# A change to a kernel

A Trainium2 kernel in raw Bass. Each change is traced through the code before it is run; then its result is given, and at the end why.

## The inputs

From the reference program:

~~~python
kernel_name = 'mk_seq_preln_d1_jaxref_r8_72e79f'
~~~

The reference program's inputs, by name, type and shape:

~~~text
L0_attn_x: float32 [2, 1024, 128]
L0_attn_W_attn: float32 [128, 384]
L0_attn_b_attn: float32 [384]
L0_attn_W_proj: float32 [128, 128]
L0_attn_b_proj: float32 [128]
L0_ffn_Wg: float32 [8, 128]
L0_ffn_W1: float32 [8, 512, 128]
L0_ffn_b1: float32 [8, 512]
L0_ffn_Wo: float32 [128, 256]
L0_ffn_bo: float32 [128]
~~~

## The kernel

This version passes the check below. Parts that the changes do not touch are left out, as marked.

~~~python
import concourse.bass as bass
from concourse import mybir
from contextlib import ExitStack
F32 = mybir.dt.float32
F32R = mybir.dt.float32r
U32 = mybir.dt.uint32
ALU = mybir.AluOpType
ACT = mybir.ActivationFunctionType
AX = mybir.AxisListType
P = 128
B, T, C = 2, 1024, 128
H, DH = 16, 8
WIN, POOLED, LEVELS = 64, 8, 4
NB = T // WIN
GH = 4
NG = H // GH
UNITS = B * NG
LK = LEVELS * POOLED
TT = T // P
SLOTS = 3
HR = GH * DH
SR = SLOTS * HR
E, HID = 8, 256
TOPK = 2
LN_EPS, GATE_EPS = 1e-5, 1e-9
QSCALE = 1.0 / float(DH) ** 0.5
PAD = WIN
C_IDENT = 0
C_BAND = C_IDENT + P
C_PADMASK = C_BAND + WIN
C_POOLW = C_PADMASK + NB * LK
C_DEN = C_POOLW + 1
C_IOTA = C_DEN + GH * DH
C_ONES = C_IOTA + E
C_SPREAD = C_ONES + P
C_SEL = C_SPREAD + P
C_HEAD = C_SEL + 2
C_COLS = C_HEAD + GH
def shape_constants(np):
    c = np.zeros((P, C_COLS), np.float32)
    c[:, C_IDENT:C_IDENT + P] = np.eye(P)
    key, qry = np.arange(P)[:, None], np.arange(WIN)[None, :]
    c[:, C_BAND:C_BAND + WIN] = np.where((key > qry) & (key <= qry + WIN), np.finfo(np.float32).max, 0.0)
    blk, lev = np.arange(NB)[:, None, None], np.arange(LEVELS)[None, :, None]
    real = np.broadcast_to(blk >= 2 ** lev, (NB, LEVELS, POOLED)).reshape(-1)
    c[:, C_PADMASK:C_PADMASK + NB * LK] = real
    weight = POOLED * 2.0 ** ((np.arange(P) % LK) // POOLED)
    c[:, C_POOLW] = weight
    for j in range(GH):
        c[j * LK:(j + 1) * LK, C_DEN + j * DH:C_DEN + (j + 1) * DH] = weight[:LK, None]
    c[:, C_IOTA:C_IOTA + E] = np.arange(E)
    c[0:2, C_ONES:C_ONES + P] = 1.0
    c[0:H, C_SPREAD:C_SPREAD + C] = np.arange(C)[None, :] // DH == np.arange(H)[:, None]
    c[0, C_SEL], c[1, C_SEL + 1] = 1.0, 1.0
    for r in range(SR + 2 * GH):
        c[r, C_HEAD + r % GH] = 1.0
    return c
GENERAL = {"bias", "xT", "qk", "kp", "v", "pv", "guard", "shiftT", "spread", "proj", "w1", "w2", "x2T", "gatelog", "hidT", "y"}
ACT_LAST = {"v", "hidT"}
ACT_FIRST = {"xT", "qk", "w1", "x2T"}
LAG = 3
GUARD_AT = [3, 2, 2, 5, 2, 2, 2]
HEADS_AT = [0, 1, 1, 3, 1, 1, 1]
SPU = 2 + NB // 2
def schedule():
    s = [("stat", 0, 0), ("stat", 0, 1), ("apply", 0, 0), ("apply", 0, 1), ("weights",), ("xT", 0, 0), ("xT", 0, 1), ("bias",), ("constants",)]
    s += [("qk", 0, t, n) for n in range(2) for t in range(2)] + [("v", 0, 0), ("pool", 0), ("kp", 0), ("v", 0, 1), ("weight columns",), ("heads", 0)]
    s += [("guard", 0, m) for m in range(4)] + [("shift", 0), ("shiftT", 0), ("pv", 0), ("heads", 1)]
    unmasked, local, norms = [], [], []
    def mask():
        s.append(("mask",) + unmasked.pop(0))
    def attend():
        u, k = local.pop(0)
        s.append(("out", u, k))
        if k % 4 == 1 and norms:
            s.append(norms.pop(0))
        if k % 4 == 3:
            norms.append(("norm", u, k // 4))
    beside = {
        0: {0: [("stat", 1, 0)], 1: [("apply", 1, 0)], 2: [("stat", 1, 1)], 3: [("apply", 1, 1)]},
        1: {6: [("xT", 1, 0)], 8: [("xT", 1, 1)]},
        2: {0: [("pool", 1)], 3: [("kp", 1)], 5: [("qk", 1, 0, 0)], 6: [("qk", 1, 1, 0)], 7: [("qk", 1, 0, 1)], 8: [("qk", 1, 1, 1)]},
        3: {7: [("v", 1, 0)], 8: [("v", 1, 1)]},
        4: {5: [("rden", 0)], 6: [("spread", 0, 0), ("spread", 0, 1)], 8: [("proj", 0, 0), ("proj", 0, 1)]},
        5: {1: [("stat2", 0, 0)], 3: [("apply2", 0, 0), ("stat2", 0, 1)], 5: [("x2T", 0, 0), ("apply2", 0, 1)], 7: [("x2T", 0, 1)]},
        6: {8: [("w2",)], 9: [("gatelog", 0)]},
        7: {0: [("gate", 0, 0)], 1: [("gate", 0, 1)], 3: [("gate", 0, 2)], 5: [("gate", 0, 3)]}}
    for i in range(E):
        beside[UNITS - 1].setdefault(i + 1, []).append(("w1", i))
    for u in range(UNITS):
        for i in range(SPU):
            s.append(("score", u, i))
            if unmasked:
                mask()
            if i >= 2:
                local.append((u, i - 2))
                unmasked.append((u, i - 2))
            if len(local) > LAG:
                attend()
            s += beside.get(u, {}).get(i, [])
            if 0 < u < UNITS - 1 and i == HEADS_AT[u]:
                s.append(("heads", u + 1))
            if u + 1 < UNITS:
                first = GUARD_AT[u]
                if first <= i < first + 4:
                    s.append(("guard", u + 1, i - first))
                if i == first + 3:
                    s.append(("shift", u + 1))
                if i == min(first + 5, SPU - 1):
                    s.append(("shiftT", u + 1))
        if u % NG == NG - 1:
            mask()
            if u == NG - 1:
                s.append(("pv", 1))
            while local:
                attend()
            s += norms
            norms.clear()
    beside = {(0, 6): [("rden", 1)], (1, 4): [("spread", 1, 0)], (1, 6): [("spread", 1, 1)], (2, 2): [("proj", 1, 0)], (2, 4): [("proj", 1, 1)],
              (2, 6): [("stat2", 1, 0)], (3, 0): [("apply2", 1, 0)], (3, 2): [("stat2", 1, 1)], (3, 6): [("apply2", 1, 1)],
              (4, 0): [("x2T", 1, 0)], (4, 4): [("x2T", 1, 1)], (5, 0): [("gatelog", 1)],
              (5, 4): [("gate", 1, 0)], (6, 0): [("gate", 1, 1)], (6, 4): [("gate", 1, 2)], (7, 0): [("gate", 1, 3)]}
    for t in range(B * TT):
        for e in range(E):
            s.append(("hidden", t, e))
            s += beside.get((t, e), [])
            if t and e == 4:
                s.append(("hidT", t - 1))
            if t and e == 6:
                s.append(("y", t - 1))
    return s + [("hidT", B * TT - 1), ("y", B * TT - 1)]
SCHEDULE = schedule()
GEN = [s for s in SCHEDULE if s[0] in GENERAL]
GEN_AT = {s: n for n, s in enumerate(GEN)}
GEN_BANKS = 3
SCORE_BANKS = 3
HID_BANKS = 5
P_RING = 5
SIG_RING = 3
TMP_RING = 5
STAGES = 4
LN_TILES = TT // 2
def build(nc, x_d, wattn_d, battn_d, wproj_d, bproj_d, wg_d, w1_d, b1_d, wo_d, bo_d, const_d, out_d):
    ctx = ExitStack()
    with ctx:
        def sb(name, shape, dt=F32):
            return ctx.enter_context(nc.sbuf_tensor(name, shape, dt))
        def sem(name):
            return ctx.enter_context(nc.semaphore(name))
        const = sb("const", [P, C_COLS])
        ident = const[:, C_IDENT:C_IDENT + P]
        band = const[:, C_BAND:C_BAND + WIN]
        rows2 = sb("rows2", [2, NB * LK + P], F32R)
        bv2 = sb("bv2", [2, C], F32R)
        bv_raw = sb("bv_raw", [2, C])
# ... lines 156 to 177 left out
        xpool = sb("xpool", [P, NB, LEVELS, POOLED])
        xpool_hi = sb("xpool_hi", [P, NB, LK], F32R)
        xpool_lo = sb("xpool_lo", [P, NB, LK], F32R)
        arena = sb("arena", [P, 4, T], F32R)
        q_hi, q_lo, k_hi, k_lo = (arena[:, n, :] for n in range(4))
        kpool = sb("kpool", [P, NB * LK])
        kpool_hi = sb("kpool_hi", [P, NB * LK], F32R)
        kpool_lo = sb("kpool_lo", [P, NB * LK], F32R)
        vwin = sb("vwin", [P, NB, C])
        vpool = sb("vpool", [P, NB, NG, WIN])
        qst = [sb(f"qst{i}", [P, T], F32R) for i in range(2)]
        qmk = [sb(f"qmk{i}", [P, GH, T], F32R) for i in range(2)]
        kst = [sb(f"kst{i}", [P, PAD + T], F32R) for i in range(2)]
        pks = sb("pks", [SR, NB * LK], F32R)
        pkm = [sb(f"pkm{i}", [P, NB, GH, LK], F32R) for i in range(2)]
        vaug = [sb(f"vaug{i}", [P, NB // 2, GH, WIN]) for i in range(2)]
        work = sb("work", [P, P_RING * 512 + 2 * NB * WIN])
# ... lines 195 to 226 left out
        ring = [work[:, i * HID:(i + 1) * HID] for i in range(SIG_RING + TMP_RING + 4)]
# ... lines 228 to 232 left out
        bank = [ctx.enter_context(nc.psum_tensor(f"bank{i}", [P, 512], F32)) for i in range(8)]
        def gen_bank(step):
            return bank[5 + GEN_AT[step] % GEN_BANKS]
# ... lines 236 to 242 left out
        zero_ready = sem("zero_ready")
# ... lines 244 to 254 left out
        qmk_in = [sem(f"qmk_in{i}") for i in range(2)]
        pkm_ready = sem("pkm_ready")
        shift_in = [sem(f"shift_in{i}") for i in range(2)]
        pks_in = sem("pks_in")
# ... lines 259 to 264 left out
        def wait_gen_done(eng, step):
            kind = step[0] in ACT_LAST
            n = sum((s[0] in ACT_LAST) == kind for s in GEN[:GEN_AT[step] + 1])
            eng.wait_ge(gen_act if kind else gen_dve, n)
        def wait_gen_full(eng, step):
            eng.wait_ge(gen_full, GEN_AT[step] + 1)
        def wait_gen_hi(eng, step):
            eng.wait_ge(gen_hi, sum(s[0] in ACT_FIRST for s in GEN[:GEN_AT[step] + 1]))
        def wait_unit_loads(eng, u, *sems):
            for pair, n in sems:
                eng.wait_ge(pair[u % 2], 16 * n * (u // 2 + 1))
        QST, KST, QMK, SHIFT = (qst_in, 3), (kst_in, 3), (qmk_in, 4), (shift_in, 2)
        block = ctx.enter_context(nc.Block())
        @block.sync
        def _(sp):
            xv = x_d.rearrange("b (t p) c -> b p t c", p=P)
            sp.dma_start(xres[:, 0:TT // 2, :], xv[0, :, 0:TT // 2, :]).then_inc(x_in[0], 16)
            sp.dma_start(xres[:, TT // 2:TT, :], xv[0, :, TT // 2:TT, :]).then_inc(x_in[1], 16)
            sp.dma_start(const[:, :], const_d).then_inc(const_in, 16)
            sp.dma_start(xres[:, TT:2 * TT, :], xv[1]).then_inc(x_in[2], 16)
            sp.dma_start(wproj[:, :], wproj_d).then_inc(late_in, 16)
            sp.dma_start(bproj_b[:, :], bproj_d.partition_broadcast(P)).then_inc(late_in, 16)
            sp.dma_start(bo_b[:, :], bo_d.partition_broadcast(P)).then_inc(late_in, 16)
            sp.dma_start(wo_raw[:, :], wo_d).then_inc(late_in, 16)
            sp.dma_start(wg_raw[:, :], wg_d).then_inc(late_in, 16)
            def move(dst, src):
                return sp.dma_start(dst.bitcast(F32), src.bitcast(F32))
            def load_w1(n):
                sp.dma_start(w1_stage[n % STAGES], w1_d[n].rearrange("(t p) c -> p t c", p=P)).then_inc(w1_in[n % STAGES], 16)
            def load_queries(u):
                b, g, s = u // NG, u % NG, u % 2
                rows = slice(g * HR, (g + 1) * HR)
                wait_gen_done(sp, ("qk", b, 0, 1))
                if u >= 2:
                    sp.wait_ge(score_full, (u - 2) * SPU + 2)
                for n, src in enumerate((q_hi, q_hi, q_lo)):
                    move(qst[s][n * HR:(n + 1) * HR, :], src[rows, :]).then_inc(qst_in[s], 16)
            def load_pooled(u):
                b, g, s = u // NG, u % NG, u % 2
                rows = slice(g * HR, (g + 1) * HR)
                if u:
                    sp.wait_ge(pkm_ready, u)
                wait_gen_done(sp, ("kp", b))
                for n, src in enumerate((kpool_hi, kpool_lo, kpool_hi)):
                    move(pks[n * HR:(n + 1) * HR, :], src[rows, :]).then_inc(pks_in, 16)
            def load_stacks(u):
                load_queries(u)
                load_pooled(u)
            def load_keys(u):
                g, s = u % NG, u % 2
                rows = slice(g * HR, (g + 1) * HR)
                wait_gen_done(sp, ("qk", u // NG, 1, 1))
                if u >= 2:
                    sp.wait_ge(score_full, (u - 1) * SPU)
                for n, src in enumerate((k_hi, k_lo, k_hi)):
                    move(kst[s][n * HR:(n + 1) * HR, PAD:], src[rows, :]).then_inc(kst_in[s], 16)
            def load_head_queries(u):
                s = u % 2
                wait_unit_loads(sp, u, QST)
                if u < 2:
                    sp.wait_ge(zero_ready, 2 * u + 2)
                for j in range(GH):
                    move(qmk[s][j:SR:GH, j, :], qst[s][j:SR:GH, :]).then_inc(qmk_in[s], 16)
            def load_local(u):
                load_keys(u)
                load_head_queries(u)
            def load_shift(u):
                s = u % 2
                wait_gen_done(sp, ("shiftT", u))
                move(qmk[s][SR:SR + 2, :, :], nshiftT[:, :]).then_inc(shift_in[s], 16)
                move(qst[s][SR:SR + 2 * GH, :], nshiftT[:, :]).then_inc(shift_in[s], 16)
            def load_denominators(b):
                sp.wait_ge(norm_done, 2 * NG * (b + 1))
                sp.dma_start(dcomp[:, :], denom[0:P:DH, :]).then_inc(den_in, 16)
            def load_reciprocals(b):
                sp.wait_ge(rden_ready, b + 1)
                sp.dma_start(rden, dcomp[:, :]).then_inc(rden_in, 16)
            load_queries(0)
            load_keys(0)
            load_pooled(0)
            load_head_queries(0)
            load_stacks(1)
            for u in range(UNITS):
                load_shift(u)
                if u == NG - 2:
                    load_local(u + 1)
                elif u == NG - 1:
                    load_stacks(u + 1)
                    load_local(u + 1)
                    load_stacks(u + 2)
                elif u + 1 < UNITS:
                    if u == NG:
                        load_denominators(0)
                    load_local(u + 1)
                    if u == NG:
                        load_reciprocals(0)
                    if u + 2 < UNITS:
                        load_stacks(u + 2)
                if u + 2 == UNITS:
                    wait_gen_full(sp, ("pv", 1))
                    wait_gen_full(sp, ("x2T", 0, 1))
                    for i in range(STAGES):
                        load_w1(i)
            for n in range(STAGES, E):
                wait_gen_done(sp, ("w1", n - STAGES))
                load_w1(n)
            load_denominators(1)
            load_reciprocals(1)
            for t in range(B * TT):
                wait_gen_done(sp, ("y", t))
                sp.dma_start(out_d[t // TT, (t % TT) * P:(t % TT + 1) * P, :], yout[t % 2][:, :]).then_inc(out_sent[t % 2], 16)
            for i in range(2):
                sp.wait_ge(out_sent[i], 16 * B * TT // 2)
        @block.gpsimd
        def _(gp):
            steps = [0]
            def then(ins):
                steps[0] += 1
                ins.then_inc(pool_step, 1)
                gp.wait_ge(pool_step, steps[0])
            then(gp.memset(nhalf[:, :], -0.5))
            def rstd_of(n):
                cols = slice(LN_TILES * (n % 2), LN_TILES * (n % 2 + 1))
                gp.wait_ge(veps_ready, n + 1)
                gp.tensor_tensor(rstd[:, cols], veps[:, cols], nhalf[:, cols], ALU.pow).then_inc(rstd_ready, 1)
            def add_bproj(b):
                gp.wait_ge(xn_ready, 2 * (b + 1))
                gp.wait_ge(late_in, 80)
                gp.tensor_tensor(xres[:, b * TT:(b + 1) * TT, :], xres[:, b * TT:(b + 1) * TT, :],
                                 bproj_b[:, :].unsqueeze(1).broadcast_to([P, TT, C]), ALU.add).then_inc(xb_ready, 1)
            def values_of(hu):
                u, h = hu // 2, hu % 2
                b, g = u // NG, u % NG
                if hu == 0 or hu == UNITS:
                    for n in range(2):
                        wait_gen_done(gp, ("v", b, n))
# ... lines 401 to 407 left out
            def blank_keys(i):
                then(gp.memset(kst[i][:, 0:PAD].bitcast(F32), 0.0))
                gp.memset(kst[i][SR:SR + 2, :].bitcast(F32), 1.0).then_inc(zero_ready, 1)
                gp.wait_ge(zero_ready, 2 * i + 1)
            def blank_queries(i):
                gp.memset(qmk[i][:, :, :].bitcast(F32), 0.0).then_inc(zero_ready, 1)
                gp.wait_ge(zero_ready, 2 * i + 2)
# ... lines 415 to 431 left out
            def fix_w1(n):
                st = w1_stage[n % STAGES]
                wait_gen_done(gp, ("bias",))
                gp.wait_ge(w1_in[n % STAGES], 16 * (n // STAGES + 1))
                then(gp.tensor_tensor(st[:, :, 0:C - 1], st[:, :, 0:C - 1], st[:, :, C - 1:C].broadcast_to([P, 4, C - 1]), ALU.subtract))
                gp.tensor_copy(st[:, :, C - 1:C], b1_col[:, 4 * n:4 * n + 4].unsqueeze(2)).then_inc(w1_fixed, 1)
            adds = 0
            for step in SCHEDULE:
                if step[0] == "norm":
                    hu = 2 * step[1] + step[2]
                    if hu + 2 < 2 * UNITS and hu + 2 != UNITS and hu + 2 != UNITS + 1:
                        values_of(hu + 2)
                elif step[0] in ("stat", "stat2") and step[1:] != (0, 0) and step != ("stat", 0, 1) or step == ("stat2", 0, 0):
                    rstd_of(n_ln)
                    n_ln += 1
                elif step == ("apply", 1, 1):
                    add_bproj(1)
                elif step == ("v", 1, 1):
                    values_of(UNITS)
                    values_of(UNITS + 1)
                elif step[0] == "w2":
                    gp.wait_ge(late_in, 80)
                    then(gp.tensor_tensor(wg_raw[:, 0:C - 1], wg_raw[:, 0:C - 1], wg_raw[:, C - 1:C].broadcast_to([E, C - 1]), ALU.subtract))
                    then(gp.memset(wg_raw[:, C - 1:C], 0.0))
                    for n in range(STAGES):
                        fix_w1(n)
                elif step[0] == "w1" and step[1] >= STAGES:
                    fix_w1(step[1])
                elif step[0] == "hidden" and step[2] > 0:
                    _, t, e = step
                    gp.wait_ge(hid_done, t * E + e + 1)
# ... lines 463 to 467 left out
        def _(act):
# ... lines 469 to 473 left out
            for i in range(2):
                act.activation(pkm[i][SR:SR + 2 * GH, :, :, :],
                               const[SR:SR + 2 * GH, C_HEAD:C_HEAD + GH].unsqueeze(1).unsqueeze(3).broadcast_to([2 * GH, NB, GH, LK]),
                               ACT.Copy).then_inc(heads_ready, 1)
            sc = lo = hn = 0
            for step in SCHEDULE:
                kind = step[0]
                if kind == "xT":
                    _, b, n = step
                    wait_gen_full(act, step)
                    if b:
                        wait_gen_full(act, ("pv", 0))
                    act.activation(xT_hi[:, PAD + 512 * n:PAD + 512 * (n + 1)], gen_bank(step)[:, :], ACT.Copy).then_inc(gen_hi, 1)
                elif kind == "qk":
                    _, b, t, n = step
                    wait_gen_full(act, step)
                    if b == 0:
                        wait_gen_done(act, ("bias",))
                    if b:
                        wait_unit_loads(act, NG - 1, QST, KST)
                        wait_unit_loads(act, NG - 2, QST, KST)
                    act.activation(arena[:, 2 * t, 512 * n:512 * (n + 1)], gen_bank(step)[:, :], ACT.Identity,
                                   bias=bias_col[:, t:t + 1]).then_inc(gen_hi, 1)
                elif kind == "v":
                    _, b, n = step
                    wait_gen_full(act, step)
                    if b:
                        act.wait_ge(vaug_ready, UNITS)
                    full = gen_bank(step)[:, :].rearrange("p (w c) -> p w c", w=4)
                    act.activation(vwin[:, 8 * n + 1:8 * n + 8:2, :], full, ACT.Copy)
                    act.activation(vwin[WIN:P, 8 * n:8 * n + 7:2, :], full[0:WIN], ACT.Copy)
                    k = 4 if n == 0 else 3
                    act.activation(vwin[0:WIN, 8 * n + 2:8 * n + 2 * k + 1:2, :], full[WIN:P, 0:k, :], ACT.Copy).then_inc(gen_act, 1)
                elif kind == "w1":
                    n = step[1]
                    wait_gen_full(act, step)
                    act.activation(w1T_hi[:, n, :], gen_bank(step)[:, :], ACT.Copy).then_inc(gen_hi, 1)
                elif kind == "x2T":
                    _, b, n = step
                    wait_gen_full(act, step)
                    act.activation(x2T[b][0][:, PAD + 512 * n:PAD + 512 * (n + 1)], gen_bank(step)[:, :], ACT.Copy).then_inc(gen_hi, 1)
                elif kind == "heads":
                    u = step[1]
                    act.wait_ge(pks_in, 48 * (u + 1))
                    if u >= 2:
                        act.wait_ge(score_full, (u - 2) * SPU + 2)
                    for j in range(GH):
                        ins = act.activation(pkm[u % 2][0:SR, :, j, :], pks[:, :].bitcast(F32).rearrange("p (c k) -> p c k", k=LK), ACT.Copy,
                                             scale=const[0:SR, C_HEAD + j:C_HEAD + j + 1])
                    ins.then_inc(pkm_ready, 1)
                elif kind == "score":
                    _, u, i = step
                    act.wait_ge(score_full, sc + 1)
                    if i < 2:
                        if u >= 2:
                            act.wait_ge(out_done, 8 * (u - 1))
                        act.activation(probp[u % 2][:, 8 * i:8 * (i + 1), :],
                                       bank[sc % SCORE_BANKS][:, :].rearrange("p (c q) -> p c q", q=WIN), ACT.Exp).then_inc(exp_done, 1)
                    else:
                        if lo >= P_RING:
                            act.wait_ge(out_done, lo - P_RING + 1)
                        act.activation(prob[lo % P_RING][:, :, :, :],
                                       bank[sc % SCORE_BANKS][:, :].rearrange("p (c j q) -> p c j q", c=2, j=GH), ACT.Exp).then_inc(exp_done, 1)
                        lo += 1
                    sc += 1
                elif kind == "norm":
                    _, u, h = step
                    hu, rows, cols = 2 * u + h, slice(32 * (u % NG), 32 * (u % NG + 1)), slice(512 * h, 512 * (h + 1))
                    act.wait_ge(out_done, 4 * (hu + 1))
                    if u == NG and h == 0:
                        wait_gen_full(act, ("proj", 0, 1))
                    act.activation(attT[rows, cols], bank[3 + hu % 2][0:32, :], ACT.Copy)
                    act.activation(denom[rows, cols], bank[3 + hu % 2][32:64, :], ACT.Copy).then_inc(norm_done, 1)
                elif kind == "gate" and step[2] == 0:
                    act.wait_ge(gsub_ready, step[1] + 1)
                    act.activation(gexp[:, :, :], gexp[:, :, :], ACT.Exp).then_inc(gexp_ready, 1)
                elif kind == "hidden":
                    act.wait_ge(hid_full, hn + 1)
                    if hn == 0:
                        act.wait_ge(out_done, 8 * UNITS)
                    if hn >= SIG_RING:
                        act.wait_ge(hid_done, hn - SIG_RING + 1)
                    act.activation(sig[hn % SIG_RING][:, :], bank[hn % HID_BANKS][:, HID:2 * HID], ACT.Sigmoid).then_inc(sig_done, 1)
                    hn += 1
                elif kind == "hidT":
                    t = step[1]
                    wait_gen_full(act, step)
                    if t >= 2:
                        wait_gen_full(act, ("y", t - 2))
                    act.activation(hidT[t % 2][:, :, :], gen_bank(step)[:, 0:HID].rearrange("p (a q) -> p a q", a=2), ACT.Copy)\
                       .then_inc(gen_act, 1)
        @block.vector
        def _(dve):
            steps = [0]
            def then(ins):
                steps[0] += 1
                ins.then_inc(dve_step, 1)
                dve.wait_ge(dve_step, steps[0])
            def statistics(tiles):
                done = lns[0] - 1
                if done > 0:
                    dve.wait_ge(xn_ready, min(done, 2 * B))
                if done > 2 * B:
                    dve.wait_ge(ln2_ready, done - 2 * B)
# ... lines 578 to 586 left out
            def normalise(tiles):
                o = LN_TILES * (lns[1] % 2)
                lns[1] += 1
                dve.wait_ge(rstd_ready, lns[1])
                for i, t in enumerate(tiles):
                    ins = dve.tensor_scalar(xnorm[:, t, :], xres[:, t, :], mv[:, o + i, 0:1], rstd[:, o + i:o + i + 1], ALU.subtract, ALU.mult)
                return ins
            def tiles_of(b, n):
                return range(b * TT + 4 * n, b * TT + 4 * n + 4)
            lns = [0, 0]
            def by_d(ap):
                return ap.rearrange("p (g j d) -> p g d j", g=NG, j=GH)
            def by_row(ap):
                return ap.rearrange("p (g d j) -> p g d j", g=NG, j=GH)
            def weights():
                dve.wait_ge(wattn_in, 64)
                dve.tensor_scalar(by_row(bias_perm[:, 0:C]), by_d(bias_row[:, 0:C]), QSCALE, None, ALU.mult)
                dve.tensor_copy(by_row(bias_perm[:, C:2 * C]), by_d(bias_row[:, C:2 * C]))
                dve.tensor_scalar(by_row(wqkv[:, 0:C]), by_d(wattn[:, 0:C]), QSCALE, None, ALU.mult)
                dve.tensor_copy(by_row(wqkv[:, C:2 * C]), by_d(wattn[:, C:2 * C]))
                then(dve.tensor_copy(wqkv[:, 2 * C:3 * C], wattn[:, 2 * C:3 * C]))
                then(dve.tensor_copy(wqkv_hi[:, :], wqkv[:, :]))
                dve.tensor_tensor(wqkv_lo[:, :], wqkv[:, :], wqkv_hi[:, :].bitcast(F32), ALU.subtract).then_inc(wqkv_ready, 1)
            def constants():
                dve.wait_ge(const_in, 16)
                dve.tensor_copy(rows2[:, 0:NB * LK], const[0:2, C_PADMASK:C_PADMASK + NB * LK])
                dve.tensor_copy(rows2[:, NB * LK:NB * LK + P], const[0:2, C_ONES:C_ONES + P])
                then(dve.tensor_copy(bv_hi[:, :], bv_raw[:, :]))
                then(dve.tensor_tensor(bv_lo[:, :], bv_raw[:, :], bv_hi[:, :].bitcast(F32), ALU.subtract))
                then(dve.tensor_scalar(bv_lo[:, :], bv_lo[:, :], const[0:2, C_SEL + 1:C_SEL + 2], None, ALU.mult))
                dve.scalar_tensor_tensor(bv2[:, :], bv_hi[:, :].bitcast(F32), const[0:2, C_SEL:C_SEL + 1], bv_lo[:, :], ALU.mult, ALU.add)\
                   .then_inc(cst_ready, 1)
            def weight_columns():
                then(dve.tensor_copy(vpool[:, :, :, 32:64].rearrange("p c g d -> p (c g) d"),
                                     const[:, C_DEN:C_DEN + 32].unsqueeze(1).broadcast_to([P, NB * NG, 32])))
            def gate(b, part):
                tiles = slice(b * TT, (b + 1) * TT)
# ... lines 624 to 629 left out
                if part == 1:
# ... lines 631 to 634 left out
                    for k in range(TOPK):
                        ins = dve.tensor_tensor(gsel[:, k, :, :], gidx_f[:, :, k:k + 1].broadcast_to([P, TT, E]),
                                                const[:, C_IOTA:C_IOTA + E].unsqueeze(1).broadcast_to([P, TT, E]), ALU.is_equal)
                    then(ins)
                if part == 2:
# ... lines 640 to 656 left out
            for step in SCHEDULE:
                kind = step[0]
                if kind in GENERAL and kind not in ACT_LAST:
                    bk = gen_bank(step)
                    (wait_gen_hi if kind in ACT_FIRST else wait_gen_full)(dve, step)
# ... lines 662 to 666 left out
                elif kind == "constants":
                    constants()
                elif kind == "weight columns":
                    weight_columns()
                elif kind == "stat":
                    _, b, n = step
                    dve.wait_ge(x_in[n if b == 0 else 2], 16)
                    statistics(tiles_of(b, n))
                elif kind == "apply":
                    normalise(tiles_of(*step[1:])).then_inc(xn_ready, 1)
                elif kind == "xT":
# ... lines 678 to 682 left out
                    dve.tensor_reduce(pool_sum[0][:, 64 * n:64 * (n + 1)], bk[:, :].rearrange("p (a k) -> p a k", k=POOLED), AX.X, ALU.add)\
                       .then_inc(gen_dve, 1)
                elif kind == "pool":
                    wait_gen_done(dve, ("xT", step[1], 1))
                    for l in range(1, LEVELS):
# ... lines 688 to 698 left out
                    dve.tensor_tensor(xpool_lo[:, :, :], xpool[:, :, :, :].rearrange("p c l k -> p c (l k)"),
                                      xpool_hi[:, :, :].bitcast(F32), ALU.subtract).then_inc(pool_ready, 1)
                elif kind == "qk":
                    _, b, t, n = step
                    cols = slice(512 * n, 512 * (n + 1))
                    dve.scalar_tensor_tensor(arena[:, 2 * t + 1, cols], bk[:, :], bias_col[:, t:t + 1],
                                             arena[:, 2 * t, cols].bitcast(F32), ALU.add, ALU.subtract).then_inc(gen_dve, 1)
                elif kind == "kp":
                    b = step[1]
                    if b:
                        dve.wait_ge(pks_in, 48 * NG)
                    then(dve.scalar_tensor_tensor(kpool[:, :], bk[:, :], bias_col[:, 1:2], const[:, C_PADMASK:C_PADMASK + NB * LK],
                                                  ALU.add, ALU.mult))
                    then(dve.tensor_copy(kpool_hi[:, :], kpool[:, :]))
                    dve.tensor_tensor(kpool_lo[:, :], kpool[:, :], kpool_hi[:, :].bitcast(F32), ALU.subtract).then_inc(gen_dve, 1)
                elif kind == "pv":
                    b = step[1]
                    if b:
                        dve.wait_ge(out_done, 8 * NG)
                    for ci in range(4):
                        src = slice(ci * LK, (ci + 1) * LK)
                        for j in range(GH):
                            ins = dve.tensor_scalar(vpool[j * LK:(j + 1) * LK, ci:NB:4, :, j * DH:(j + 1) * DH],
                                                    bk[src, :].rearrange("p (c g x) -> p c g x", c=4, g=NG)[:, :, :, j * DH:(j + 1) * DH],
                                                    const[src, C_POOLW:C_POOLW + 1], None, ALU.mult)
                    ins.then_inc(gen_dve, 1)
                elif kind == "guard":
                    _, u, m = step
                    if u and m == 0:
                        dve.wait_ge(shift_ready, u)
                    sc = bk[:, :].rearrange("p (i c j l k) -> p i c j l k", i=2, c=2, l=LEVELS, k=POOLED)
# ... lines 730 to 734 left out
                    dve.tensor_reduce(mx[WIN:P, :, :], sc[WIN:P, :, 1, :, 0, :], AX.X, ALU.max).then_inc(gen_dve, 1)
                elif kind == "shift":
                    u = step[1]
                    wait_gen_done(dve, ("guard", u, 3))
                    if u:
                        wait_gen_full(dve, ("shiftT", u - 1))
                    then(dve.tensor_reduce(nshift[:, :, :].rearrange("p j i -> p i j"), lmax[:, :, :, :], AX.X, ALU.min, negate=True))
                    then(dve.tensor_copy(nshift_parts[:, 0, :, :], nshift[:, :, :]))
                    dve.tensor_tensor(nshift_parts[:, 1, :, :], nshift[:, :, :], nshift_parts[:, 0, :, :].bitcast(F32), ALU.subtract)\
                       .then_inc(shift_ready, 1)
                elif kind == "shiftT":
                    u = step[1]
                    if u:
                        wait_unit_loads(dve, u - 1, SHIFT)
                    dve.tensor_copy(nshiftT[:, :], bk[0:2 * GH * TT, 0:P]).then_inc(gen_dve, 1)
                elif kind == "mask":
                    _, u, k = step
                    dve.wait_ge(exp_done, u * SPU + 2 + k + 1)
                    dve.tensor_tensor(prob[lo % P_RING][:, :, :, :].rearrange("p c j q -> p (c j) q"),
                                      prob[lo % P_RING][:, :, :, :].rearrange("p c j q -> p (c j) q"),
                                      band.unsqueeze(1).broadcast_to([P, 2 * GH, WIN]), ALU.min).then_inc(mask_done, 1)
                    lo += 1
                elif kind == "rden":
                    dve.wait_ge(den_in, 16 * (step[1] + 1))
                    dve.reciprocal(dcomp[:, :], dcomp[:, :]).then_inc(rden_ready, 1)
                elif kind == "spread":
                    _, b, h = step
                    cols = slice(512 * h, 512 * (h + 1))
                    dve.wait_ge(norm_done, 2 * NG * (b + 1))
                    dve.tensor_tensor(attT[:, cols], attT[:, cols], bk[:, :], ALU.mult).then_inc(gen_dve, 1)
                elif kind == "proj":
# ... lines 766 to 817 left out
        def _(pe):
            def split3(out, lhs, rhs, start=True, stop=True):
                pe.matmul(out, lhs[0], rhs[0], start=start, stop=False)
                pe.matmul(out, lhs[0], rhs[1], start=False, stop=False)
                return pe.matmul(out, lhs[1], rhs[0], start=False, stop=stop)
            wq, wk, wv = (tuple(w[:, t * C:(t + 1) * C] for w in (wqkv_hi, wqkv_lo)) for t in range(3))
            sc = lo = hn = 0
            for step in SCHEDULE:
# ... lines 826 to 831 left out
                if kind == "bias":
                    pe.wait_ge(wqkv_ready, 1)
                    for t in range(2):
                        ins = pe.matmul(bk[:, t:t + 1], bias_perm[0:1, t * C:(t + 1) * C], const[0:1, C_ONES:C_ONES + 1], start=True, stop=True)
                    ins = pe.transpose(bk[:, P:P + 4 * E], b1_rows, ident[0:4 * E, 0:4 * E])
                elif kind == "xT":
# ... lines 838 to 840 left out
                        pe.wait_ge(const_in, 16)
                    for i in range(4):
                        ins = pe.transpose(bk[:, i * P:(i + 1) * P], xnorm[:, b * TT + 4 * n + i, :], ident)
                elif kind == "qk":
                    _, b, t, n = step
                    pe.wait_ge(xt_ready, 2 * b + n + 1)
                    cols = slice(PAD + 512 * n, PAD + 512 * (n + 1))
                    ins = split3(bk[:, :], (wq, wk)[t], (xT_hi[:, cols], xT_lo[:, cols]))
                elif kind == "kp":
                    pe.wait_ge(pool_ready, step[1] + 1)
                    ins = split3(bk[:, :], wk, tuple(x[:, :, :].rearrange("p c k -> p (c k)") for x in (xpool_hi, xpool_lo)))
                elif kind == "v":
                    _, b, n = step
                    pe.wait_ge(xt_ready, 2 * b + n + 1)
                    for i in range(4):
                        t = 4 * n + i
                        rows = slice(PAD + t * P, PAD + (t + 1) * P)
                        out = bk[:, i * C:(i + 1) * C]
                        split3(out, (xT_hi[:, rows], xT_lo[:, rows]), wv, stop=False)
                        ins = pe.matmul(out, rows2[:, NB * LK:NB * LK + P], bv2[:, :], start=False, stop=True)
                elif kind == "pv":
                    pe.wait_ge(cst_ready, 1)
                    for i in range(4):
                        out = bk[:, i * C:(i + 1) * C]
                        split3(out, tuple(x[:, 4 * i:4 * i + 4, :].rearrange("p c k -> p (c k)") for x in (xpool_hi, xpool_lo)), wv, stop=False)
                        ins = pe.matmul(out, rows2[:, 4 * i * LK:4 * (i + 1) * LK], bv2[:, :], start=False, stop=True)
                elif kind == "guard":
                    _, u, m = step
                    wait_unit_loads(pe, u, QST)
                    pe.wait_ge(pkm_ready, u + 1)
                    for i in range(2):
                        t = 2 * m + i
                        ins = pe.matmul(bk[:, i * 256:(i + 1) * 256], qst[u % 2][0:SR, t * P:(t + 1) * P],
                                        pkm[u % 2][0:SR, 2 * t:2 * t + 2, :, :].rearrange("p c j k -> p (c j k)"), start=True, stop=True)
                elif kind == "shiftT":
                    pe.wait_ge(shift_ready, step[1] + 1)
                    ins = pe.transpose(bk[0:2 * GH * TT, 0:P], nshift_parts[:, :, :, :].bitcast(F32).rearrange("p n j i -> p (n j i)"), ident)
                elif kind == "spread":
                    _, b, n = step
                    pe.wait_ge(rden_in, 16 * (b + 1))
                    ins = pe.matmul(bk[:, :], const[0:H, C_SPREAD:C_SPREAD + C], rden[:, 512 * n:512 * (n + 1)], start=True, stop=True)
                elif kind == "proj":
                    _, b, n = step
                    wait_gen_done(pe, ("spread", b, n))
                    pe.wait_ge(late_in, 80)
                    for i in range(4):
                        t = 4 * n + i
                        ins = pe.matmul(bk[:, i * C:(i + 1) * C], attT[:, t * P:(t + 1) * P], wproj[:, :], start=True, stop=True)
                elif kind == "w1":
                    pe.wait_ge(w1_fixed, step[1] + 1)
                    if step[1] == 0:
                        wait_unit_loads(pe, UNITS - 1, QST, KST)
                        wait_unit_loads(pe, UNITS - 2, QST, KST)
                    for i in range(4):
                        ins = pe.transpose(bk[:, i * P:(i + 1) * P], w1_stage[step[1] % STAGES][:, i, :], ident)
                elif kind == "w2":
                    pe.wait_ge(w1_fixed, STAGES)
                    for i in range(2):
                        pe.transpose(bk[:, i * P:(i + 1) * P], wo_raw[:, i * P:(i + 1) * P], ident)
# ... lines 900 to 922 left out
                elif kind == "score":
# ... lines 924 to 928 left out
                    if i == 0:
                        pe.wait_ge(heads_ready, min(u, 1) + 1)
                        wait_unit_loads(pe, u, SHIFT)
                    if i < 2:
                        for k in range(8):
                            c = 8 * i + k
                            ins = pe.matmul(out[:, k * WIN:(k + 1) * WIN], pkm[s][0:SR + 2 * GH, c, :, :].rearrange("p j k -> p (j k)"),
                                            qst[s][0:SR + 2 * GH, c * WIN:(c + 1) * WIN], start=True, stop=True)
                    else:
                        if i == 2:
                            wait_unit_loads(pe, u, KST, QMK)
                        for k in range(2):
                            c = 2 * (i - 2) + k
                            ins = pe.matmul(out[:, k * 256:(k + 1) * 256], kst[s][0:SR + 2, c * WIN:c * WIN + P],
                                            qmk[s][0:SR + 2, :, c * WIN:(c + 1) * WIN], start=True, stop=True)
                    ins.then_inc(score_full, 1)
                    sc += 1
                elif kind == "out":
# ... lines 947 to 950 left out
                    if k % 4 == 0:
                        pe.wait_ge(vaug_ready, hu + 1)
                        if hu >= 2:
                            pe.wait_ge(norm_done, hu - 1)
                    if k == 0 and u % NG == 0:
                        wait_gen_done(pe, ("pv", u // NG))
                    for i in range(2):
                        c = 2 * k + i
                        o = ob[0:64, (c % 8) * WIN:(c % 8 + 1) * WIN]
                        for j in range(GH):
                            pe.matmul(o, vaug[hu % 2][:, c % 8, j, :], prob[lo % P_RING][:, i, j, :], start=(j == 0), stop=False)
                        ins = pe.matmul(o, vpool[:, c, u % NG, :], probp[u % 2][:, c, :], start=False, stop=True)
                    ins.then_inc(out_done, 1)
                    lo += 1
                elif kind == "hidden":
# ... lines 966 to 969 left out
                    elif hn < SCORE_BANKS:
                        pe.wait_ge(exp_done, UNITS * SPU)
                    if hn == 0:
                        wait_gen_done(pe, ("w1", E - 1))
                        pe.wait_ge(norm_done, 2 * UNITS)
                    if e == 0 and t % TT == 0:
                        wait_gen_done(pe, ("x2T", b, 1))
                    rows = slice(PAD + (t % TT) * P, PAD + (t % TT + 1) * P)
# ... lines 978 to 982 left out
_INS = ["L0_attn_x", "L0_attn_W_attn", "L0_attn_b_attn", "L0_attn_W_proj", "L0_attn_b_proj", "L0_ffn_Wg", "L0_ffn_W1",
        "L0_ffn_b1", "L0_ffn_Wo", "L0_ffn_bo"]
def kernel(**inputs):
# ... lines 986 to 990 left out
    for name in _INS:
        a = np.ascontiguousarray(inputs[name])
        arrays[name] = a
        args.append(nc.dram_tensor(name, a.shape, mybir.dt.from_np(a.dtype), kind="ExternalInput").ap())
    arrays["shape_constants"] = shape_constants(np)
    args.append(nc.dram_tensor("shape_constants", (P, C_COLS), F32, kind="ExternalInput").ap())
    args.append(nc.dram_tensor("out", (B, T, C), F32, kind="ExternalOutput").ap())
# ... lines 998 to 1001 left out
~~~

## The check

Each version is built for the chip and then run in the instruction-level simulator with its race detector on. The run must end, and the outputs must be finite and agree with the reference within bounds. A version can fail by a data race, a semaphore race, a deadlock, NaN or inf, wrong values, a read of memory that it has not written, or a refusal by the build. The simulator fills memory that was never written with NaN and refuses most reads of bytes that still belong to an earlier tile.

## Change 1, to the kernel above

~~~diff
--- before.py
+++ after.py
@@ -59,13 +59,14 @@
 ACT_LAST = {"v", "hidT"}
 ACT_FIRST = {"xT", "qk", "w1", "x2T"}
 LAG = 3
-GUARD_AT = [3, 2, 2, 5, 2, 2, 2]
-HEADS_AT = [0, 1, 1, 3, 1, 1, 1]
+GUARD_AT = [2, 0, 0, 5, 2, 0, 0]
+HEADS_AT = {(u, 6 + j): [(u + 2, j)] for u in range(UNITS - 2) if (u + 2) % NG > 1 for j in range(GH)}
+HEADS_AT.update({(NG - 1, 3): [(NG, 0), (NG, 1)], (NG - 1, 4): [(NG, 2), (NG, 3)], (NG, 0): [(NG + 1, 0), (NG + 1, 1)], (NG, 1): [(NG + 1, 2), (NG + 1, 3)]})
 SPU = 2 + NB // 2
 def schedule():
     s = [("stat", 0, 0), ("stat", 0, 1), ("apply", 0, 0), ("apply", 0, 1), ("weights",), ("xT", 0, 0), ("xT", 0, 1), ("bias",), ("constants",)]
-    s += [("qk", 0, t, n) for n in range(2) for t in range(2)] + [("v", 0, 0), ("pool", 0), ("kp", 0), ("v", 0, 1), ("weight columns",), ("heads", 0)]
-    s += [("guard", 0, m) for m in range(4)] + [("shift", 0), ("shiftT", 0), ("pv", 0), ("heads", 1)]
+    s += [("qk", 0, t, n) for n in range(2) for t in range(2)] + [("v", 0, 0), ("pool", 0), ("kp", 0), ("v", 0, 1), ("weight columns",), *[("heads", 0, j) for j in range(GH)]]
+    s += [("guard", 0, m) for m in range(4)] + [("shift", 0), ("shiftT", 0), ("pv", 0), *[("heads", 1, j) for j in range(GH)]]
     unmasked, local, norms = [], [], []
     def mask():
         s.append(("mask",) + unmasked.pop(0))
@@ -77,7 +78,7 @@
         if k % 4 == 3:
             norms.append(("norm", u, k // 4))
     beside = {
-        0: {0: [("stat", 1, 0)], 1: [("apply", 1, 0)], 2: [("stat", 1, 1)], 3: [("apply", 1, 1)]},
+        0: {5: [("stat", 1, 0)], 7: [("apply", 1, 0), ("stat", 1, 1)], 9: [("apply", 1, 1)]},
         1: {6: [("xT", 1, 0)], 8: [("xT", 1, 1)]},
         2: {0: [("pool", 1)], 3: [("kp", 1)], 5: [("qk", 1, 0, 0)], 6: [("qk", 1, 1, 0)], 7: [("qk", 1, 0, 1)], 8: [("qk", 1, 1, 1)]},
         3: {7: [("v", 1, 0)], 8: [("v", 1, 1)]},
@@ -98,15 +99,14 @@
             if len(local) > LAG:
                 attend()
             s += beside.get(u, {}).get(i, [])
-            if 0 < u < UNITS - 1 and i == HEADS_AT[u]:
-                s.append(("heads", u + 1))
+            s += [("heads",) + h for h in HEADS_AT.get((u, i), [])]
             if u + 1 < UNITS:
                 first = GUARD_AT[u]
                 if first <= i < first + 4:
                     s.append(("guard", u + 1, i - first))
                 if i == first + 3:
                     s.append(("shift", u + 1))
-                if i == min(first + 5, SPU - 1):
+                if i == first + 4:
                     s.append(("shiftT", u + 1))
         if u % NG == NG - 1:
             mask()
@@ -303,7 +303,7 @@
                 b, g, s = u // NG, u % NG, u % 2
                 rows = slice(g * HR, (g + 1) * HR)
                 if u:
-                    sp.wait_ge(pkm_ready, u)
+                    sp.wait_ge(pkm_ready, GH * u)
                 wait_gen_done(sp, ("kp", b))
                 for n, src in enumerate((kpool_hi, kpool_lo, kpool_hi)):
                     move(pks[n * HR:(n + 1) * HR, :], src[rows, :]).then_inc(pks_in, 16)
@@ -355,11 +355,11 @@
                 elif u + 1 < UNITS:
                     if u == NG:
                         load_denominators(0)
+                    if u + 2 < UNITS:
+                        load_stacks(u + 2)
                     load_local(u + 1)
                     if u == NG:
                         load_reciprocals(0)
-                    if u + 2 < UNITS:
-                        load_stacks(u + 2)
                 if u + 2 == UNITS:
                     wait_gen_full(sp, ("pv", 1))
                     wait_gen_full(sp, ("x2T", 0, 1))
@@ -513,14 +513,12 @@
                     wait_gen_full(act, step)
                     act.activation(x2T[b][0][:, PAD + 512 * n:PAD + 512 * (n + 1)], gen_bank(step)[:, :], ACT.Copy).then_inc(gen_hi, 1)
                 elif kind == "heads":
-                    u = step[1]
+                    _, u, j = step
                     act.wait_ge(pks_in, 48 * (u + 1))
                     if u >= 2:
                         act.wait_ge(score_full, (u - 2) * SPU + 2)
-                    for j in range(GH):
-                        ins = act.activation(pkm[u % 2][0:SR, :, j, :], pks[:, :].bitcast(F32).rearrange("p (c k) -> p c k", k=LK), ACT.Copy,
-                                             scale=const[0:SR, C_HEAD + j:C_HEAD + j + 1])
-                    ins.then_inc(pkm_ready, 1)
+                    act.activation(pkm[u % 2][0:SR, :, j, :], pks[:, :].bitcast(F32).rearrange("p (c k) -> p c k", k=LK), ACT.Copy,
+                                   scale=const[0:SR, C_HEAD + j:C_HEAD + j + 1]).then_inc(pkm_ready, 1)
                 elif kind == "score":
                     _, u, i = step
                     act.wait_ge(score_full, sc + 1)
@@ -867,7 +865,7 @@
                 elif kind == "guard":
                     _, u, m = step
                     wait_unit_loads(pe, u, QST)
-                    pe.wait_ge(pkm_ready, u + 1)
+                    pe.wait_ge(pkm_ready, GH * (u + 1))
                     for i in range(2):
                         t = 2 * m + i
                         ins = pe.matmul(bk[:, i * 256:(i + 1) * 256], qst[u % 2][0:SR, t * P:(t + 1) * P],
~~~

### Trace

1. Hunks in order.
 - Constants: GUARD_AT becomes [2,0,0,5,2,0,0]. HEADS_AT becomes a dict from (unit, i) to (unit, j).
 - Prologue: heads 0 and 1 are split into four steps each.
 - `beside[0]`: the b=1 statistics and applies move from i=0..3 to i=5, 7, 7, 9.
 - Loop: heads come from the dict, and shiftT sits at first+4.
 - `load_pooled` waits for `GH * u` on `pkm_ready`.
 - SP loop: `load_stacks(u + 2)` moves ahead of `load_local(u + 1)` and `load_reciprocals(0)`.
 - ACT: one activation and one `pkm_ready` increment per j.
 - PE guard: waits for `GH * (u + 1)`.

2. Is each head emitted once and in order? The comprehension admits u+2 in {2,3,6,7}. This gives heads 2 at (0,6..9), 3 at (1,6..9), 6 at (4,6..9) and 7 at (5,6..9). The update adds heads 4 at (3,3),(3,4) and heads 5 at (4,0),(4,1). No keys collide. With the prologue that is 8 units × 4 = 32 increments, in ascending unit order, all on ACT. GH, NG and UNITS are defined earlier.

3. Does `pkm_ready` still mean the same thing? After heads u it is 4(u+1). The guard of u waits for 4(u+1), and `load_pooled(u)` waits for 4u, which is all four reads of pks by heads u-1. Guard 2 waits for 12 and load_pooled(3) for 12. Both printed waits were rescaled. Scores read pkm after guards of the same unit on PE, so they inherit the wait.

4. Can early heads overwrite pkm still in use? Heads 2 at (0,6) writes pkm[0], last read by guard 0 and scores (0,0),(0,1). ACT waits for score_full ≥ 2, and those guards precede on PE, whose matmuls complete in program order. Heads 3 at (1,6) waits for 12. Heads 5 at (4,0) waits for 32 and heads 7 for 52. The line `act.wait_ge(score_full, (u - 2) * SPU + 2)` covers every j.

5. SP first trip, u=0: load_shift(0), then load_stacks(2). Queries 2 wait for score_full 2; scores (0,0) and (0,1) need SHIFT(0), already issued. Pooled 2 waits for pkm_ready 8, the prologue heads. Then load_local(1). At (0,6) ACT needs pks_in 144, which is pooled 2. No cycle here.

6. Trip u=1: load_shift(1) needs shiftT(1), now at (0,6). Its guards at (0,2..5) need QST(1) from the preamble. Queries 3 wait for score_full 12. Between score(1,0) and score(1,1) PE now has guard(2,0), needing QST(2) (trip 0) and pkm_ready 12 (heads 2, unit 0). Both are available. Pooled 3 waits for 12, and load_local(2) for score_full 10. Score(1,2) needs local 1, issued in trip 0.

7. Trips 2 and 3. Guard 3 at (2,0..3) needs QST(3) from trip 1 and pkm_ready 16 from (1,6..9). kp(1) at (2,3) waits for pks_in 192, supplied by pooled 3. In trip 2, load_local(3) waits for 20. ACT qk(1) at (2,5) needs KST(3), which is that load. Trip 3: load_stacks(4) needs qk at (2,7), score_full 22 and pkm_ready 16. load_local(4) needs 30. load_stacks(5) needs 32 and pkm_ready 20, from heads 4 at (3,3),(3,4). Guard 4 at (3,5) follows these.

8. Trip 4 is the place where a move could close a cycle. load_shift(4) needs shiftT at (3,9). Denominators need norm_done 8, flushed at the end of unit 3. load_stacks(6) now precedes load_reciprocals(0). It needs score_full 42 and pkm_ready 24, the latter from heads 5 at (4,0),(4,1). Heads 5 need pks_in 288 from trip 3. PE blocks on rden_in only at spread (4,6), after score(4,1); rden is at (4,5). Local 5 needs 40. The reciprocals therefore get issued.

9. Last trips. Trip 5: load_stacks(7) needs 52 and pkm_ready 28. Score(5,0), guard(6,0) and score(5,1) need SHIFT(5), QST(6) and heads 6, all supplied already. Trip 6: local 7 needs 60; w1 loads need x2T(0,1) at (5,7). Trip 7: shiftT(7) at (6,4). Units 6 and 7 complete.

10. Could queries u+2 overwrite qst while `load_head_queries(u)` still reads it? Score(u,0..1) do not wait for QMK; only score(u,2) does. So the wait for 10u+2 gives no direct edge from qmk_in. Previously, load_local(u+1) sat between and waited for QST(u+1), a DMA issued later on the SP queue. Now, for u = 0, 1, 4 and 5, that wait comes after. What remains is the SHIFT(u) wait by score(u,0): both shift DMAs are issued after head_queries(u) on the same queue, and score_full 10u+2 follows them. The Trainium skill says completion is not FIFO per issuing engine, though on one SDMA engine a later descriptor's completion implies earlier reads are finished. Neither arrangement has a direct qmk_in wait; both lean on a later DMA of the same queue. In the steady state head_queries(u) is issued near score(u-1,1) and the overwrite near score(u,1), almost a unit later. The direct edge stays missing, so a small race risk remains open.

11. The qmk write by head_queries(u+1) follows load_keys(u+1), waiting for 10u, so scores of u-1 are done. load_shift(u+1) needs shiftT(u+1) from PE, after all scores of unit u-1. nshiftT is guarded by `wait_unit_loads(dve, u - 1, SHIFT)`; nshift_parts by the wait for shiftT(u-1) full.

12. Does moving the statistics break slots or Pool order? The order stays stat, apply, stat, apply. For stat(1,1), the printed done count is at most the applies already queued. GpSimd follows the same schedule. add_bproj(1) now waits for the apply at (0,9), before norm(0,0) at (1,2). Out(0,4) at (0,9) needs vaug_ready 2, whose values_of call is not produced by the printed loop and so sits in unprinted lines ahead of it. xT(1,0) at (1,6) still follows the applies. The statistics and values_of bodies are partly left out.

13. General banks: GEN_AT is rebuilt from the new schedule, so ring and counts follow. shiftT at first+4 comes after shift at first+3 in each unit, and for u=3 it is i=9 as before. Operand shapes in the new activation are unchanged; no space grows.

14. Forecast: every changed threshold matches the four increments per unit, and no SP wait closes a cycle. The riskiest access is the earlier qst overwrite, held by `score_full` 10u+2 through SHIFT(u) and queue order. A pass is expected, with a data race as the leading alternative.

Verdict before the run: it passes the check (chance of passing: 84 in 100).

### Result

The version failed with a data race.

~~~text
RaceCondition: Single-core race (core 0)
WRITE(qst0) without proper synchronization with prior op READ(qst0) that updates qmk_in0 to 16, but this WRITE only waited on qmk_in0 >= 0. Both are SDMA packets (numbered per (queue, engine) ring, over the whole run, in the order their producers registered them): prior is packets on HWDGE queue of SP (qSPDynamicHW) engines 0,1,2,3,4,5,6,7,8,9,10,11 (#18 on engine 0); current is packets on HWDGE queue of SP (qSPDynamicHW) engines 0,1,2,3,4,5,6,7,8,9,10,11,12,13,14,15 (#32 on engine 0): the two DMAs spray these bytes over their engines differently (or the simulator does not know which engine mo [cut]
Prior Instruction I-75 :  SP DMACopy wait:S[zero_ready]>=2 out=[dt.float32@qmk0_set:[[16384, 24], [1, 1024]]] in=[dt.float32@qst0_set:[[4096, 24], [1, 1024]]] queue=qSPDynamicHW mode=Copy oob_is_err=True cce_op=AluOpType.bypass single_packet=False ant_dge_precooked=False  update:S[qmk_in0]+=16
Current Instruction I-95 :  SP DMACopy out=[dt.float32@qst0_set+65536:[[1024, 32], [1, 1024]]] in=[dt.float32@arena_set+263168:[[4096, 32], [1, 1024]]] queue=qSPDynamicHW mode=Copy oob_is_err=True cce_op=AluOpType.bypass single_packet=False ant_dge_precooked=False  update:S[qst_in0]+=16
~~~

## Trying a fix

Step 10 found this fault: I-95 is `load_queries(2)` writing `q_lo` into `qst0`, and I-75 is a `load_head_queries(0)` read counted by `qmk_in0`. The repair must wait for all four reads: 64 for unit 0. `load_queries` covers every caller; the message is cut.

~~~diff
--- before.py
+++ after.py
@@ -298,4 +298,5 @@
                 if u >= 2:
                     sp.wait_ge(score_full, (u - 2) * SPU + 2)
+                    wait_unit_loads(sp, u - 2, QMK)
                 for n, src in enumerate((q_hi, q_hi, q_lo)):
                     move(qst[s][n * HR:(n + 1) * HR, :], src[rows, :]).then_inc(qst_in[s], 16)
~~~

The added wait requires 64 * ((u - 2) // 2 + 1) on the matching `qmk_in`, so all reads of that `qst` buffer have landed before it is overwritten. Their DMAs are always issued earlier on SP, and their `zero_ready` wait needs only early Pool work, so no cycle closes. The next increments come later on SP. The remaining risk is a second race in left-out lines around the moved guards or statistics; a pass is more likely. Chance of passing: 88 in 100.

The patched version passed the check.

The run confirms that the `qmk_in` wait closes the reported race and that no new fault appears in the simulator; the patched version was not run on a chip. The patch cures the fault and keeps every moved step. It gives up only letting an overwrite be issued before those reads complete. A QST(u+1) wait ahead of `load_stacks(u + 2)` would not be enough: in trip 1 it would count the loads of `load_stacks(2)`, which trip 0 issues before `load_head_queries(1)`, so it would say nothing of those reads of `qst1`. The forecast's "needs only early Pool work" guesses at left-out lines: the calls of `blank_queries` are not printed.

## Why change 1 failed

The deciding rule comes from the Trainium skill's DMA page: nothing orders DMAs across the 16 engines, and a later completion covers earlier reads only on its own engine. By the same page, k divides both outer dims, so the two SHIFT(0) DMAs use 2 and 8 engines. They leave engines 8 to 11 of the reads uncovered.

Before the change, `load_local(1)` ran first. Its `wait_unit_loads(sp, u, QST)` waited for 32-row loads on 16 engines, queued after the reads.

A chip lacks the order too, though the long gap makes actual corruption uncertain (not run).

The trace in hindsight. Step 10 reached the right pair and even named the lost QST(u+1) wait, then treated the two orders as equal: "both lean on a later DMA of the same queue". It never counted engines. `qmk[s][j:SR:GH, j, :]` has 24 rows, so k = 12. `qmk[s][SR:SR + 2, :, :]` and `qst[s][SR:SR + 2 * GH, :]` have 2 and 8 rows against 64 in `nshiftT`, so k = 2 and 8. The `qst` loads have 32 rows, so k = 16. These printed shapes show that the old wait covered the reads and SHIFT does not.

The "almost a unit later" distance is elapsed time, not an ordering. Step 14 repeats the error with "held by `score_full` 10u+2 through SHIFT(u) and queue order". The rescaled `pkm_ready` thresholds of step 3 recount correctly.

To carry over. When a DMA overwrite is moved ahead of another load's wait on the same HWDGE queue, check whether that wait was the indirect proof that earlier DMA reads had finished. Compute k for both from their outer dims, since a later DMA on fewer engines proves nothing about the rest.
